# A change to a kernel

A Trainium2 kernel in raw Bass. Each change is traced through the code before it is run; then its result is given, and at the end why.

## The inputs

From the reference program:

~~~python
kernel_name = 'mk_perceiver_d1_seqx_r2_348fa1'
~~~

The reference program's inputs, by name, type and shape:

~~~text
x: float32 [32, 32, 512]
ctx_768: float32 [32, 257, 384]
L0_xattn_ln1_g: float32 [512]
L0_xattn_ln1_b: float32 [512]
L0_xattn_ln2_g: float32 [384]
L0_xattn_ln2_b: float32 [384]
L0_xattn_Wq: float32 [512, 512]
L0_xattn_bq: float32 [512]
L0_xattn_Wk: float32 [384, 512]
L0_xattn_bk: float32 [512]
L0_xattn_Wv: float32 [384, 512]
L0_xattn_bv: float32 [512]
L0_xattn_Wo: float32 [512, 512]
L0_xattn_bo: float32 [512]
L0_attn_Wq: float32 [512, 512]
L0_attn_bq: float32 [512]
L0_attn_Wk: float32 [512, 512]
L0_attn_bk: float32 [512]
L0_attn_Wv: float32 [512, 512]
L0_attn_bv: float32 [512]
L0_attn_Wo: float32 [512, 512]
L0_attn_bo: float32 [512]
L0_ffn_gate_w: float32 [8, 512]
L0_ffn_balance_bias: float32 [8]
L0_ffn_w1: float32 [8, 1024, 512]
L0_ffn_w2: float32 [8, 512, 1024]
~~~

## The kernel

This version passes the check below. Parts that the changes do not touch are left out, as marked.

~~~python
from contextlib import ExitStack
import numpy as np
import concourse.bass as bass
from concourse import mybir
F32 = mybir.dt.float32
F16 = mybir.dt.float16
I32 = mybir.dt.int32
U32 = mybir.dt.uint32
ALU = mybir.AluOpType
ACT = mybir.ActivationFunctionType
AX = mybir.AxisListType
ds = bass.ds
P = 128
B, L, D = 32, 32, 512
KEYS, DC = 257, 384
KC, CC = D // P, DC // P
TOK = B * L
TILES = TOK // P
PAIRS = TILES // 2
BT = P // L
HEADS, HD = 16, 32
E, EH = 8, 1024
HC = EH // P
# ... lines 24 to 29 left out
ROW = D + 8
C_TOKEN, C_G1, C_E1, C_G2, C_E2 = range(D, D + 5)
W2_AT = KC * EH
EXPERT = KC * EH + HC * D
# ... lines 34 to 36 left out
PIECE = EXPERT // W_PIECES
ROW_SLOTS = 2
CHOSEN = 4096.0
ROUTED = ((0, TILES - 4), (TILES - 4, TILES - 2), (TILES - 2, TILES))
# ... lines 41 to 51 left out
for _name, _width in (("before", P), ("low", E * E), ("tile_no", 32), ("steps", E * STEPS), ("places", ON_CHIP * P)):
# ... lines 53 to 75 left out
rotated k_exp sv_ps sv ss_ps softmax_step s_sub s_exp s_pT p_cols ao_ps ao_hi ao_lo sy_ps x_post x_plus_sbo
ln4_ve ln4_rstd xf xf_hi xf_lo xfT_ps xfT z_ps z out_init
route rt_sel hot rt_cnt_ps rt_exp rt_slots rt_map zrow_fill zrow xs_zero rows_set scattered
xg_in0 xg_in1 fields xgT_ps xgT0 xgT turning h_ps h h_hi h_lo hT_ps0 hT_ps1 hT0 hT1 y2_ps y2 gate_parts gate idx scat added out_spare
finished staged w_hi w1_lo w2_lo""".split()
def program(nc, t_in, out):
    with ExitStack() as ctx:
# ... lines 83 to 89 left out
        xs_dram = nc.dram_tensor("routed_rows", (E * TOK + P, ROW), F32).ap()
# ... lines 91 to 98 left out
        wbuf = sb("wbuf", [P, 2 * EXPERT])
# ... lines 100 to 131 left out
        c = Carve(wbuf, 0, EXPERT)
# ... lines 133 to 137 left out
        c = Carve(wbuf, EXPERT, 2 * EXPERT)
        wqT, wkT = c.take(KC, D), c.take(KC, KW)
        c = Carve(wbuf, EXPERT, 2 * EXPERT)
        swq, swk, swv, swo = c.take(KC, D), c.take(KC, D), c.take(KC, D), c.take(KC, D)
        c = Carve(wbuf, KC * DC + CC * D, EXPERT)
        swq16, swk16 = (c.take(KC * D).bitcast(F16).rearrange("p (a k d) -> p a k d", a=2, k=KC) for _ in range(2))
        swv16 = (c.take(KC * D // 2).bitcast(F16).rearrange("p (k d) -> p k d", k=KC),
                 wbuf[:, EXPERT:EXPERT + KC * D // 2].bitcast(F16).rearrange("p (k d) -> p k d", k=KC))
        swo16 = wbuf[:, EXPERT + 2 * KC * D:EXPERT + 3 * KC * D].bitcast(F16).rearrange("p (a k d) -> p a k d", a=2, k=KC)
# ... lines 147 to 202 left out
        ln4_n = c.take(2, D)
# ... lines 204 to 206 left out
        xf = shared[:, :].rearrange("p (t r) -> p t r", t=TILES)
        xf16 = shared[:, :].bitcast(F16).rearrange("p (t r) -> p t r", t=TILES)
# ... lines 209 to 218 left out
        emap, emap_cmp, first_of, packed, row_at = c.take(32), c.take(32, E), c.take(32), c.take(32), c.take(32)
# ... lines 220 to 222 left out
        expert0 = wbuf[:, 0:EXPERT]
        c = Carve(ctx_region, 0, 4 * BT * 2 * DC)
        stage = c.take(EXPERT)
# ... lines 226 to 231 left out
        HIGH, LOW = 0, EXPERT
        slot_i = ints[:, 0:2 * TILES].rearrange("p (a t) -> p a t", a=2)
        map_i = ints[:, 16:16 + 160].rearrange("p (a t) -> p a t", a=5)
        idx = ints[:, 176:178]
        tokens = ints[:, 178:180]
        used, last_tile = ints[:, 180:181], ints[:, 181:182]
        xg_in = (s["xg_in0"], s["xg_in1"])
        block = ctx.enter_context(nc.Block())
        def last_of(engine):
            return engine.value_load(last_tile[0:1, :], min_val=E, max_val=SLOT_TILES - 1)
        @block.sync
        def _(sp):
            x_tiles = x[:, :].rearrange("p (t d) -> p t d", t=TILES)
            x_dram = t_in["x"].rearrange("(t p) d -> p t d", p=P)
            def load_w(w, name, sem):
                sp.dma_start(w, t_in[name].rearrange("(k p) e -> p k e", p=P)).then_inc(sem, 16)
            def load_ctx(tile):
                sp.dma_start(
# ... lines 250 to 252 left out
            def load_expert(e, dst):
                for n in range(W_PIECES):
                    if e > 1:
                        sp.wait_ge((s["w1_lo"], s["w2_lo"])[n // 2], 2 * (e - 1) + n % 2 + 1)
                    piece = slice(n * PIECE, (n + 1) * PIECE)
                    sp.dma_start(dst[:, piece], t_in["experts"][e][:, piece]).then_inc(s["staged"], 16)
                    sp.wait_ge(s["staged"], 16 * (e * W_PIECES + n + 1))
            def load_ctxT(tile):
                sp.dma_start(ctxT[:, tile % 2].rearrange("p c b k -> p (c b k)"), t_in["ctxT"][tile]).then_inc(ctxT_in[tile % 2], 16)
            sp.dma_start(ln2_rows, t_in["ln2_rows"]).then_inc(qk_in[0], 16)
            for e in range(KC):
                part = slice(e * P, (e + 1) * P)
                sp.dma_start(wkT[:, e, :], t_in["wkT"][part, :]).then_inc(qk_in[e], 16)
                if e == 1:
                    sp.dma_start(x_tiles[:, 0:2], x_dram[:, 0:2]).then_inc(s["x_in0"], 16)
                sp.dma_start(wqT[:, e, :], t_in["wqT"][part, :]).then_inc(qk_in[e + 1], 16)
            sp.dma_start(cols[:, :], t_in["cols"]).then_inc(s["cols_in"], 16)
            sp.dma_start(consts[:, :], t_in["consts"]).then_inc(s["const_in"], 16)
# ... lines 271 to 273 left out
            sp.dma_start(left_row[0:B, :], t_in["ctx_768"][:, KEYS - 1, :]).then_inc(s["left_in"], 16)
# ... lines 275 to 277 left out
            sp.dma_start(x_tiles[:, 2:4], x_dram[:, 2:4]).then_inc(s["x_in1"], 16)
            load_ctx(2)
            sp.dma_start(rows[:, :], t_in["rows"]).then_inc(s["rows_in"], 16)
            sp.dma_start(token_no[:, :], t_in["token_no"]).then_inc(s["rows_in"], 16)
            load_ctx(3)
            sp.dma_start(x_tiles[:, 4:TILES], x_dram[:, 4:TILES]).then_inc(s["x_in"], 16)
            load_w(gate_w[:, :, :], "gate_wT", s["self_vo_in"])
            sp.dma_start(late_consts[:, :], t_in["late_consts"]).then_inc(s["self_vo_in"], 16)
            for pair in range(1, PAIRS):
                for t in range(2):
                    sp.wait_ge(s["sc_ps"], 2 * pair - 1 + t)
                    load_ctxT(2 * pair + t)
                if pair + 1 < PAIRS:
                    for t in range(2):
                        sp.wait_ge(s["cv_ps"], 2 * pair - 1 + t)
                        load_ctx(2 * pair + 2 + t)
                if pair == 2:
                    sp.wait_ge(s["qkb_ps"], 1)
                    load_w(swq, "swqT", s["self_qk_in"])
                    load_w(swk, "swkT", s["self_qk_in"])
            load_w(swv, "swvT", s["self_vo_in"])
            load_w(swo, "swoT", s["self_vo_in"])
            sp.wait_ge(s["zrow"], 1)
            sp.dma_start(xs_dram.rearrange("(n p) r -> p n r", p=P),
                         zrow[:, None, :].to_broadcast([P, E * TILES + 1, ROW])).then_inc(s["xs_zero"], 16)
# ... lines 303 to 310 stand in the diff
            sp.wait_ge(s["finished"], 1)
        @block.tensor
        def _(pe):
            def transposes(dst, pieces, sem, identity=ident):
                at = 0
                for piece in pieces:
                    n = piece.shape[0]
                    last = nc.tensor.transpose(dst[0:piece.shape[1], at:at + n], piece, identity[0:n, 0:n])
                    at += n
                last.then_inc(sem, 1)
            def queries_T(pair):
                for t in range(2):
                    pe.wait_ge(s["ln2_out"], 2 * pair + t + 1)
                    for k in range(KC):
                        at = k % 2 * 256 + t * P
                        last = nc.tensor.transpose(bank[k // 2][:, at:at + P], xn[:, t, k * P:(k + 1) * P], ident)
                    last.then_inc(s["x1T_ps"], 1)
# ... lines 328 to 502 left out
            def scores(pair):
                pe.wait_ge(s["rotated"], 2 * pair + 2 if pair else 1)
                pe.wait_ge(s["k_exp"], pair + 1)
                for t in range(2):
# ... lines 507 to 512 left out
                    mm.then_inc(s["ss_ps"], 1)
            def choices_before(n):
                lo, hi = ROUTED[n]
                pe.wait_ge(s["rt_sel"], n + 1)
                some = sel[:, lo:hi, :].rearrange("p t e -> p (t e)")
                for b, weights in zip(COUNT_BANKS[n], (late("before"), const("ones"))):
                    nc.tensor.matmul(bank[b][:, lo * E:hi * E], weights, some, start=True, stop=True).then_inc(s["rt_cnt_ps"], 1)
# ... lines 520 to 552 left out
            def features_T(pair):
                pe.wait_ge(s["sv"], min(2 * pair + 4, TILES))
                for t in range(2):
                    pe.wait_ge(s["xf"], 2 * pair + t + 1)
                    transposes(bank[6 + t], [ln4_n[:, t, k * P:(k + 1) * P] for k in range(KC)], s["xfT_ps"])
            def logits(pair):
                if pair + 2 < PAIRS:
                    pe.wait_ge(s["sk"], 2 * pair + 6)
                for t in range(2):
# ... lines 562 to 565 left out
                    mm.then_inc(s["z_ps"], 1)
            asked(0)
            for pair in range(PAIRS):
                last = pair + 1 == PAIRS
# ... lines 570 to 579 left out
                if not last:
                    queries_T(pair + 1)
                context_sums(pair)
                if last:
# ... lines 584 to 594 left out
            for pair in range(PAIRS):
                last = pair + 1 == PAIRS
                if last:
# ... lines 598 to 616 left out
            def first_rows(n, tiles):
                for tile in tiles:
                    pe.wait_ge(s["hot"], tile + 1)
                    pe.wait_ge(s["xf_lo"], tile + 1)
                    for part in range(2):
                        for k in range(KC):
                            at = part * D + k * P
                            mm = nc.tensor.matmul(bank[ROWS_BANK[n] + part][:, k * P:(k + 1) * P], xf16[:, tile, at:at + P],
                                                  hot[:, tile, n * P:(n + 1) * P],
                                                  start=False, stop=(tile == TILES - 1), skip_group_check=True)
                if tile == TILES - 1:
                    mm.then_inc(s["xgT_ps"], 1)
            pe.wait_ge(s["rt_slots"], 1)
            choices_before(1)
            no_rows(0)
            first_rows(0, range(0, ROUTED[0][1]))
            features_T(PAIRS - 1)
# ... lines 634 to 640 stand in the diff
            first_rows(0, range(*ROUTED[2]))
            def first_tile_product():
                at = 2 * EXPERT
                pe.wait_ge(s["rt_slots"], len(ROUTED))
                pe.wait_ge(s["xgT0"], 1)
                for w_part, x_parts in ((HIGH, (0, 1)), (LOW, (0,))):
                    for half in range(2):
                        for k in range(KC):
                            if w_part == LOW:
                                pe.wait_ge(s["w1_lo"], k // 2 + 1)
                            else:
                                pe.wait_ge(s["w_hi"], k // 2 + 1)
                            for x_part in x_parts:
                                column = at + w_part + k * EH + half * 512
                                mm = nc.tensor.matmul(bank[half][:, :], xgT[:, 0, x_part, k * P:(k + 1) * P],
# ... lines 656 to 659 left out
            def experts_of(tile):
                packed = pe.value_load(map_i[0:1, 3, ds(tile, 1)], min_val=0, max_val=16 ** 3 - 1)
                return [(ready, ready % 2 * (2 * EXPERT)) for ready in (packed % 16, packed // 16 % 16, packed // 256)]
            def first_product(tile, b, expert):
                ready, at = expert
                pe.wait_ge(s["w1_lo"], ready * 2)
# ... lines 666 to 673 left out
            def hidden_T(tile):
                for part, cut, done in ((0, s["h_hi"], s["hT_ps0"]), (1, s["h_lo"], s["hT_ps1"])):
                    pe.wait_ge(cut, tile + 1)
                    transposes(bank[2 + part][:, :].bitcast(F16), [h16[:, part, k * P:(k + 1) * P] for k in range(HC)], done, ident16)
            def second_product(tile, b, expert):
                ready, at = expert
                pe.wait_ge(s["w2_lo"], ready * 2)
                pe.wait_ge(s["hT0"], tile + 1)
                pe.wait_ge(s["hT1"], tile + 1)
                for k in range(HC):
                    for h_part, w_part in ((0, HIGH), (0, LOW), (1, HIGH)):
                        mm = nc.tensor.matmul(bank[5 + b][:, :], hT[b][:, h_part, k * P:(k + 1) * P],
                                              w16[:, ds(at + (w_part + W2_AT + k * D), D)],
                                              start=(k == 0 and h_part + w_part == 0), stop=(k == HC - 1 and h_part == 1))
# ... lines 688 to 703 stand in the diff
            act.wait_ge(s["route"], 1)
            nc.scalar.activation(q_bias, neg_half[:, 0:2], ACT.Exp)
            act.wait_ge(s["cols_in"], 16)
            def biased(dst, first, ps_sem, count, bias, sem):
                for n in range(2):
                    act.wait_ge(ps_sem, count + n + 1)
                    for i in range(2):
                        e = 2 * n + i
                        op = scaled(dst[:, e, :], bank[first + n][:, i * 256:i * 256 + 256], 1.0 / W_SCALE, col(bias, e))
                    op.then_inc(sem, 1)
            def scaled(dst, src_, scale, bias):
                return nc.scalar.activation(dst, src_, ACT.Identity, scale=scale, bias=bias)
            def queries_out(pair):
                act.wait_ge(s["x1T_ps"], 2 * pair + 2)
# ... lines 718 to 806 left out
            def turned_out(pair):
                if pair:
                    act.wait_ge(s["ss_ps"], 2 * pair)
# ... lines 810 to 815 left out
            def features_high(pair):
                for t in range(2):
                    tile = 2 * pair + t
                    nc.scalar.copy(xf16[:, tile, 0:D], ln4_n[:, t, :]).then_inc(s["xf_hi"], 1)
                    act.wait_ge(s["x_post"], tile + 1)
                    act.dma_start(out[tile * P:(tile + 1) * P, :], x[:, tile * D:(tile + 1) * D]).then_inc(s["out_init"], 16)
            def gate_exp(n):
                lo, hi = ROUTED[n]
                act.wait_ge(s["z"], hi)
                nc.scalar.activation(sig[:, lo:hi], z[:, lo:hi], ACT.Exp, scale=-1.0).then_inc(s["rt_exp"], 1)
# ... lines 826 to 856 left out
            for pair in range(PAIRS):
                last = pair + 1 == PAIRS
                if last:
# ... lines 860 to 863 left out
                if not last:
                    turned_out(pair + 1)
                if pair and not last:
                    features_out(pair - 1)
                    features_high(pair - 1)
                if last:
# ... lines 870 to 882 left out
                if not last:
                    key_columns(pair + 1)
            def load_rows(tile, b):
                first = act.value_load(map_i[0:1, 4, ds(tile, 1)], min_val=0, max_val=E * TOK)
                act.dma_start(xg[:, b, :], xs_dram[ds(first, P), :]).then_inc(xg_in[b], 16)
            def cut_next_high(tile, pieces):
                new = act.value_load(map_i[0:1, 2, ds(tile, 1)], min_val=0, max_val=1)
                with act.If(new == 1):
                    ready = act.value_load(map_i[0:1, 0, ds(tile, 1)], min_val=1, max_val=E)
                    at = act.value_load(map_i[0:1, 1, ds(tile, 1)], min_val=0, max_val=2 * EXPERT)
                    cut_high(stage, at * -1 + 2 * EXPERT, pieces, ready * (16 * W_PIECES))
# ... lines 894 to 918 left out
            gate_exp(1)
            cut_high(expert0, 2 * EXPERT, (0, 1, 2), 0)
            features_out(PAIRS - 1)
            features_high(PAIRS - 1)
            gate_exp(2)
            cut_high(expert0, 2 * EXPERT, (3,), 0)
            nc.scalar.activation(sc_nb, neg_half[:, 0:2], ACT.Silu)
            def first_rows_out(n, sem, step):
                act.wait_ge(s["xgT_ps"], n + 1)
                for part in range(2):
                    op = nc.scalar.copy(xgT[:, n, part, :], bank[ROWS_BANK[n] + part][:, :])
                op.then_inc(sem, step)
            first_rows_out(0, s["xgT0"], 1)
            silu(0)
# ... lines 933 to 942 stand in the diff
                with act.If(i * 2 < last):
                    for u in (1, 2):
                        hidden(i * 2 + u, u % 2, i * 16 + u * 16)
                        cut_next_high(i * 2 + (u - 1), (2, 3))
                        cut_next_high(i * 2 + u, (0, 1))
                        hidden_copy(i * 2 + u, u % 2)
                        gated(i * 2 + (u - 1), (u - 1) % 2)
            gated(last, 0)
        @block.vector
        def _(dve):
            steps = {"norm_step": 0, "softmax_step": 0, "max_step": 0, "route": 0}
            def count(op, name, wait=True):
                op.then_inc(s[name], 1)
                steps[name] += 1
# ... lines 957 to 962 left out
            def norm_mean(stats_, mv_, ve_, ve_sem, n):
                for i in range(n):
                    count(nc.vector.bn_aggr(mv_[:, i, :], stats_[:, i, :]), "norm_step", wait=(i == n - 1))
                nc.vector.tensor_scalar(ve_, mv_[:, :, 1], EPS, None, ALU.add).then_inc(ve_sem, 1)
            def normalise(dst, src, mean, inverse):
                return nc.vector.tensor_scalar(dst, src, mean, inverse, ALU.subtract, ALU.mult)
# ... lines 969 to 988 left out
            def fold(e):
# ... lines 990 to 995 left out
                nc.vector.scalar_tensor_tensor(key_w, wk_sum[:, e:e + 1].to_broadcast([P, DC]), -1.0 / DC, key_w, ALU.mult,
                                               ALU.add).then_inc(s["folded"], 1)
            def value_bias():
# ... lines 999 to 1003 left out
                nc.vector.tensor_tensor(bv_total, bv_total, cols[:, COLS["bv"]], ALU.add).then_inc(s["bv_step"], 1)
# ... lines 1005 to 1007 left out
            def query_second(pair):
# ... lines 1009 to 1013 left out
                nc.vector.tensor_scalar(ve2, ve2, EPS, None, ALU.add).then_inc(s["ln2_ve"], 1)
# ... lines 1015 to 1024 left out
            def queries_low(pair):
                dve.wait_ge(s["x1_hi"], pair + 1)
                nc.vector.tensor_tensor(x1[:, 1], x1T, x1[:, 0], ALU.subtract).then_inc(s["x1_lo"], 1)
            def values_low(k):
                dve.wait_ge(s["m2_hi"], k + 1)
                nc.vector.scalar_tensor_tensor(m2[:, 1, k, :], bank[(6, 7, 3)[k]][:, :], ln2_g_scaled[:, k:k + 1], m2[:, 0, k, :],
                                               ALU.mult, ALU.subtract).then_inc(s["m2_lo"], 1)
            def context_max(pair):
                dve.wait_ge(s["q_bias"], pair + 1)
                for t in range(2):
# ... lines 1035 to 1040 left out
                    count(nc.vector.tensor_tensor(sc_u[:, one], sc_max[:, one], q_bias[:, one], ALU.add), "max_step")
                    nc.vector.tensor_scalar(sc_nb[:, one], q_bias[:, one], sc_u[:, one], X_SCALE, ALU.subtract, ALU.mult)\
# ... lines 1043 to 1064 left out
            def context_residual(pair, tiles=(0, 1)):
                for t in tiles:
                    tile = 2 * pair + t
                    dve.wait_ge(s["y_ps"], tile + 1)
                    nc.vector.scalar_tensor_tensor(x_at(tile), bank[6 + t][:, :], 1.0 / W_SCALE, x_at(tile), ALU.mult, ALU.add)\
                        .then_inc(s["x_new"], 1)
            def sums_low(pair):
                for t in range(2):
                    dve.wait_ge(s["x2a_hi"], 2 * pair + t + 1)
                    tile_at = slice(t * P, (t + 1) * P)
                    nc.vector.tensor_tensor(x2a[:, 1, :, tile_at], bank[4 + t][:, 0:DC].rearrange("p (k t) -> p k t", k=CC),
                                            x2a[:, 0, :, tile_at], ALU.subtract).then_inc(s["x2a_lo"], 1)
# ... lines 1077 to 1089 left out
            def normalised_low(pair):
                for t in range(2):
                    dve.wait_ge(s["xnT"], 2 * pair + t + 1)
                    tile_at = slice(t * P, (t + 1) * P)
                    nc.vector.tensor_tensor(xnT[:, 1, :, tile_at], bank[t][:, :].rearrange("p (k t) -> p k t", k=KC),
                                            xnT[:, 0, :, tile_at], ALU.subtract).then_inc(s["xnT_lo"], 1)
            def cut_self_low(n):
                dve.wait_ge(s["sw_hi"], n + 1)
                w, (high, low_part) = self_weights[n]
                nc.vector.scalar_tensor_tensor(low_part, w, W_SCALE, high, ALU.mult, ALU.subtract).then_inc(s["sw_lo"], 1)
# ... lines 1100 to 1107 left out
            nc.vector.tensor_tensor(two_rows[:, :], ident[0:64, 0:1].to_broadcast([64, P]), ident[0:64, 32:33].to_broadcast([64, P]),
                                    ALU.add)
# ... lines 1110 to 1115 left out
            for d in range(KC):
                dve.wait_ge(s["m1_hi"], d + 1)
                nc.vector.scalar_tensor_tensor(m1[:, 1, d, :], bank[2 + d][:, 0:DC], W_SCALE, m1[:, 0, d, :], ALU.mult, ALU.subtract)\
# ... lines 1119 to 1124 left out
            nc.vector.tensor_reduce(bias_total, bias_terms, AX.X, ALU.add).then_inc(s["bias_const"], 1)
# ... lines 1126 to 1128 left out
            nc.vector.tensor_tensor(bias16[:, 1, :], bias_of[:, 0:KC], bias16[:, 0, :], ALU.subtract).then_inc(s["left_bias"], 1)
# ... lines 1130 to 1139 left out
            for pair in range(PAIRS):
# ... lines 1141 to 1144 left out
                if pair == 0:
# ... lines 1146 to 1149 left out
                    nc.vector.tensor_tensor(bo, bank[5][0:64, :], bo, ALU.add).then_inc(s["bvo"], 1)
# ... lines 1151 to 1155 left out
                    nc.vector.scalar_tensor_tensor(bo16[32:64, :], row("bo")[32:64, :], W_SCALE, bo16[32:64, :],
                                                   ALU.mult, ALU.subtract).then_inc(s["bvo"], 1)
# ... lines 1158 to 1206 left out
            def join(pair, n):
# ... lines 1208 to 1210 left out
                nc.vector.tensor_tensor(buf, buf, sw, ALU.add).then_inc(s["rotated"], 1)
            def attended_low(pair):
                for t in range(2):
                    dve.wait_ge(s["ao_hi"], 2 * pair + t + 1)
                    for k in range(KC):
                        op = nc.vector.scalar_tensor_tensor(ao[:, 1, t, k, :], bank[2 + t][:, k * P:(k + 1) * P], col("sbv", k),
                                                            ao[:, 0, t, k, :], ALU.add, ALU.subtract)
                    op.then_inc(s["ao_lo"], 1)
            by_head = [P, HEADS, L]
            def softmax(pair):
                for t in range(2):
                    tile = 2 * pair + t
                    dve.wait_ge(s["ss_ps"], tile + 1)
                    scores = bank[t][:, :].rearrange("p (h l) -> p h l", l=L)
                    count(nc.vector.tensor_reduce(s_max[:, t, :], scores, AX.X, ALU.max), "softmax_step")
                    nc.vector.tensor_tensor(by_place(soft[:, t, :]), scores, s_max[:, t, :, None].to_broadcast(by_head),
                                            ALU.subtract).then_inc(s["s_sub"], 1)
                for t in range(2):
                    tile = 2 * pair + t
                    dve.wait_ge(s["s_exp"], tile + 1)
                    count(nc.vector.tensor_reduce(s_sum[:, t, :], by_place(soft[:, t, :]), AX.X, ALU.add), "softmax_step")
# ... lines 1232 to 1237 left out
            def last_stats(pair):
                for t in range(2):
# ... lines 1240 to 1242 left out
                    nc.vector.scalar_tensor_tensor(x_at(tile), bank[4 + t][:, :], 1.0 / W_SCALE, x_at(tile), ALU.mult, ALU.add)\
                        .then_inc(s["x_post"], 1)
                    dve.wait_ge(s["x_post"], tile + 1)
                    count(nc.vector.bn_stats(stats[:, t, :], x_at(tile)), "norm_step", wait=(t == 1))
                    if pair + 2 == PAIRS and t == 0:
                        choose_experts(0)
                    if pair + 1 == PAIRS and t == 0:
                        mark(0)
                norm_mean(stats, mv, ve, s["ln4_ve"], 2)
                if pair + 2 == PAIRS:
                    choose_scores(0)
            def last_scale(pair):
                dve.wait_ge(s["ln4_rstd"], pair + 1)
                if pair:
# ... lines 1257 to 1268 stand in the diff
                    dve.wait_ge(s["z_ps"], tile + 1)
                    nc.vector.tensor_tensor(z[:, tile, :], bank[LOGIT_BANK[pair] + t][:, 0:E], row("balance"), ALU.add)\
                        .then_inc(s["z"], 1)
            tt, ts = nc.vector.tensor_tensor, nc.vector.tensor_scalar
            def then(op):
                count(op, "route")
            def choose_rank(n):
                lo, hi = ROUTED[n]
                tiles, some = hi - lo, slice(lo, hi)
                dve.wait_ge(s["z"], hi)
                full = [P, tiles, E, E]
                apart, tied = cmp_a[:, 0:tiles], cmp_b[:, 0:tiles]
                apart_flat, tied_flat = (a.rearrange("p t a b -> p t (a b)") for a in (apart, tied))
                then(tt(apart, z[:, some, None, :].to_broadcast(full), z[:, some, :, None].to_broadcast(full), ALU.subtract))
                then(nc.vector.scalar_tensor_tensor(tied_flat, apart_flat, 0.0, low[:, None, :].to_broadcast([P, tiles, E * E]),
                                                    ALU.is_equal, ALU.mult))
                then(nc.vector.scalar_tensor_tensor(apart_flat, apart_flat, 0.0, tied_flat, ALU.is_gt, ALU.add))
                then(nc.vector.tensor_reduce(rank[:, some], apart, AX.X, ALU.add))
                ts(sel[:, some], rank[:, some], 2.0, None, ALU.is_lt).then_inc(s["rt_sel"], 1)
            def choose_experts(n):
                lo, hi = ROUTED[n]
                tiles, some = hi - lo, slice(lo, hi)
                ts(chosen[:, 0, some], rank[:, some], 0.0, None, ALU.is_equal)
                then(ts(chosen[:, 1, some], rank[:, some], 1.0, None, ALU.is_equal))
                then(tt(picked[:, :, some], chosen[:, :, some],
                        late("tile_no")[:, None, None, 1:E + 1].to_broadcast([P, 2, tiles, E]), ALU.mult))
                then(nc.vector.tensor_reduce(fields_at(some, C_E1), picked[:, :, some], AX.X, ALU.add))
            def choose_scores(n):
                lo, hi = ROUTED[n]
                tiles, some = hi - lo, slice(lo, hi)
                dve.wait_ge(s["rt_exp"], n + 1)
                then(ts(sig[:, some], sig[:, some], 1.0, None, ALU.add))
                then(nc.vector.reciprocal(sig[:, some], sig[:, some]))
                then(tt(picked[:, :, some], chosen[:, :, some], sig[:, None, some, :].to_broadcast([P, 2, tiles, E]), ALU.mult))
                then(nc.vector.tensor_reduce(gate_of_token[:, :, some], picked[:, :, some], AX.X, ALU.add))
            def choose_gates(n):
                lo, hi = ROUTED[n]
                tiles, some = hi - lo, slice(lo, hi)
                then(nc.vector.scalar_tensor_tensor(gate_sum[:, some], gate_of_token[:, 0, some], 1e-6, gate_of_token[:, 1, some],
                                                    ALU.add, ALU.add))
                then(nc.vector.reciprocal(gate_sum[:, some], gate_sum[:, some]))
                then(nc.vector.scalar_tensor_tensor(fields_at(some, C_G1), gate_of_token[:, :, some], 1.0 / W_SCALE,
                                                    gate_sum[:, None, some].to_broadcast([P, 2, tiles]), ALU.mult, ALU.mult))
            def fields_at(some, first):
                return xf[:, some, first:first + 3:2].rearrange("p t n -> p n t")
            def place(n):
                lo, hi = ROUTED[n]
                within, whole = COUNT_BANKS[n]
                some = slice(lo, hi)
                dve.wait_ge(s["rt_cnt_ps"], 2 * n + 2)
                for tile in range(lo, hi):
                    then(tt(base[:, tile + 1, :], bank[whole][:, tile * E:(tile + 1) * E], base[:, tile, :], ALU.add))
                then(tt(slot[:, some], bank[within][:, lo * E:hi * E].rearrange("p (t e) -> p t e", e=E), base[:, some, :], ALU.add))
            def mark(n):
                lo, hi = ROUTED[n]
                some = slice(lo, hi)
                dve.wait_ge(s["rt_sel"], n + 1)
                then(nc.vector.scalar_tensor_tensor(hot_at[:, some], sel[:, some, 0], -CHOSEN, slot[:, some, 0], ALU.mult, ALU.add))
                for tile in range(lo, hi):
                    ts(hot[:, tile, :], late("places"), hot_at[:, tile:tile + 1], None, ALU.is_equal).then_inc(s["hot"], 1)
            def slots_out(n):
                lo, hi = ROUTED[n]
                some = slice(lo, hi)
                then(tt(picked[:, :, some], chosen[:, :, some], slot[:, None, some, :].to_broadcast([P, 2, hi - lo, E]), ALU.mult))
                then(nc.vector.tensor_reduce(slot_f[:, :, some], picked[:, :, some], AX.X, ALU.add))
                nc.vector.tensor_copy(slot_i[:, :, some], slot_f[:, :, some]).then_inc(s["rt_slots"], 1)
            def tiles_of_experts():
                nc.vector.memset(first_of[:, 0:1], 1.0)
                by_step = [P, E, STEPS]
                then(tt(over, base[:, TILES, :, None].to_broadcast(by_step),
                        late("steps").rearrange("p (e n) -> p e n", e=E), ALU.is_gt))
                then(nc.vector.tensor_reduce(ntile, over, AX.X, ALU.add))
                then(tt(ahead_tmp, ntile[:, None, :].to_broadcast([P, E, E]), low.rearrange("p (a b) -> p a b", a=E), ALU.mult))
                then(nc.vector.tensor_reduce(ahead, ahead_tmp, AX.X, ALU.add))
                tt(used, ahead[:, E - 1:E], ntile[:, E - 1:E], ALU.add)
                ts(skipped, ntile, -float(P), float(TOK), ALU.mult, ALU.add)
# ... lines 1345 to 1361 stand in the diff
                    dve.wait_ge(s["w_hi"], before + (n + 1))
                    piece = slice(n * PIECE, (n + 1) * PIECE)
                    nc.vector.scalar_tensor_tensor(w16[:, ds(at + (LOW + n * PIECE), PIECE)], src_[:, piece], W_SCALE,
                                                   w16[:, ds(at + (HIGH + n * PIECE), PIECE)], ALU.mult, ALU.subtract)\
                        .then_inc((s["w1_lo"], s["w2_lo"])[n // 2], 1)
            low = late("low")
            dve.wait_ge(s["self_vo_in"], 4 * 16)
            then(ts(base[:, 0, :], late("tile_no")[:, 0:E], float(TOK), None, ALU.mult))
            turn(0, 0)
            join(0, 0)
            turn(0, 1)
            normalised_low(1)
            join(0, 1)
            cut_self_low(3)
            for pair in range(PAIRS):
                last = pair + 1 == PAIRS
                softmax(pair)
                if last:
# ... lines 1380 to 1382 left out
                if not last:
# ... lines 1384 to 1391 left out
                    logits_out(pair - 1)
                if pair + 2 < PAIRS:
                    turn_cos(pair + 1, 0)
                if last:
                    choose_rank(1)
                    place(0)
                    slots_out(0)
                attended_low(pair)
                if pair + 2 < PAIRS:
                    normalised_low(pair + 2)
                    turn_sin(0)
                if pair + 2 == PAIRS:
                    choose_rank(0)
                last_stats(pair)
# ... lines 1406 to 1423 stand in the diff
            def cut_next_low(tile, pieces):
                new = dve.value_load(map_i[0:1, 2, ds(tile, 1)], min_val=0, max_val=1)
                with dve.If(new == 1):
                    ready = dve.value_load(map_i[0:1, 0, ds(tile, 1)], min_val=1, max_val=E)
                    at = dve.value_load(map_i[0:1, 1, ds(tile, 1)], min_val=0, max_val=2 * EXPERT)
                    cut_low(stage, at * -1 + 2 * EXPERT, pieces, ready * W_PIECES)
            def fields_from(row_, b):
                nc.vector.tensor_copy(tokens[:, b:b + 1], row_[:, 0:1].bitcast(I32)).then_inc(s["fields"], 1)
                nc.vector.tensor_copy(fields[:, b, :], row_[:, C_G1 - C_TOKEN:C_E2 + 1 - C_TOKEN]).then_inc(s["fields"], 1)
            def rows_fields(tile, b, landed):
                dve.wait_ge(s["idx"], tile - 1)
                dve.wait_ge(xg_in[b], landed)
                fields_from(xg[:, b, D:ROW], b)
            def cut_hidden(tile):
                dve.wait_ge(s["h"], tile * 2 + 2)
                nc.vector.tensor_copy(h16[:, 0, :], h).then_inc(s["h_hi"], 1)
                dve.wait_ge(s["h_hi"], tile + 1)
                tt(h16[:, 1, :], h, h16[:, 0, :], ALU.subtract).then_inc(s["h_lo"], 1)
            def hidden_copy(tile, b):
                dve.wait_ge(s["hT_ps1"], tile + 1)
                nc.vector.tensor_copy(hT[b][:, 1, :], bank[3][:, :].bitcast(F16)).then_inc(s["hT1"], 1)
            def gate_of(tile, b):
                expert = emap[:, ds(tile, 1)]
                field = {at: fields[:, b, at - C_G1:at - C_G1 + 1] for at in (C_G1, C_E1, C_G2, C_E2)}
                dve.wait_ge(s["fields"], tile * 2 + 2)
                for n, (g_col, e_col) in enumerate(((C_G1, C_E1), (C_G2, C_E2))):
                    op = ts(gates[:, b, n:n + 1], field[e_col], expert, field[g_col], ALU.is_equal, ALU.mult)
                op.then_inc(s["gate_parts"], 1)
                dve.wait_ge(s["gate_parts"], tile + 1)
# ... lines 1453 to 1459 stand in the diff
            cut_low(expert0, 2 * EXPERT, (2, 3), 0)
            hidden_copy(0, 0)
# ... lines 1462 to 1467 stand in the diff
            with dve.Fori(0, (SLOT_TILES - 1) // 2) as i:
                with dve.If(i * 2 < last):
                    for u in (1, 2):
                        rows_fields(i * 2 + (u + 1), (u + 1) % 2, i * 16 + u * 16)
                        cut_hidden(i * 2 + u)
                        cut_next_low(i * 2 + (u - 1), (2, 3))
                        cut_next_low(i * 2 + u, (0, 1))
                        hidden_copy(i * 2 + u, u % 2)
                        gate_of(i * 2 + u, u % 2)
        @block.gpsimd
        def _(pool):
            def inverse_root(name, count, out_, in_, n, parts=P):
                pool.wait_ge(s[f"{name}_ve"], count)
                nc.gpsimd.tensor_tensor(out_, in_, neg_half[0:parts, 0:n], ALU.pow).then_inc(s[f"{name}_rstd"], 1)
# ... lines 1482 to 1508 left out
            def plus_sbo(pair):
                for t in range(2):
                    tile = 2 * pair + t
                    pool.wait_ge(s["ln3_out"], tile + 1)
                    nc.gpsimd.tensor_tensor(x_at(tile), x_at(tile), row("sbo"), ALU.add).then_inc(s["x_plus_sbo"], 1)
            def features_low(pair):
                for t in range(2):
                    tile = 2 * pair + t
                    pool.wait_ge(s["xf_hi"], tile + 1)
                    nc.gpsimd.tensor_tensor(xf16[:, tile, D:2 * D], ln4_n[:, t, :], xf16[:, tile, 0:D], ALU.subtract)\
                        .then_inc(s["xf_lo"], 1)
            pool.wait_ge(s["rotated"], 2)
            plus_sbo(0)
            plus_sbo(1)
            pool.wait_ge(s["y_ps"], TILES)
            pool.wait_ge(s["rows_in"], 32)
            nc.gpsimd.memset(zrow, 0.0).then_inc(s["zrow_fill"], 1)
            pool.wait_ge(s["zrow_fill"], 1)
# ... lines 1527 to 1556 stand in the diff
                if not first:
                    pool.wait_ge(s["scat"], tile * 16)
                pool.sem_inc(s["added"], 1)
                nc.gpsimd.indirect_dma_start(
                    out, bass.IndirectOffsetOnAxis(idx[:, slot_no:slot_no + 1].bitcast(U32), axis=0), y_out[:, slot_no, :], None,
                    compute_op=ALU.add).then_inc(s["scat"], 16)
# ... lines 1563 to 1569 stand in the diff
                with pool.If(i * 2 < last):
                    for u in (1, 2):
                        add_rows(i * 2 + u, u % 2)
            pool.wait_ge(s["scat"], last * 16 + 16)
            pool.wait_ge(xg_in[0], last * 8 + 16)
            pool.wait_ge(xg_in[1], last * 8 + 16)
            pool.sem_inc(s["finished"], 1)
def constants():
    c = np.zeros((P, CONST_W), np.float32)
    p = np.arange(P)
    c[:, CONST["ident"]] = np.eye(P)
    c[:, CONST["ones"]] = 1.0
    half = HD // 2
    theta = np.float32(10000.0) ** (-np.arange(half, dtype=np.float32) / half)
    angle = theta[p % half][:, None] * np.arange(L, dtype=np.float32)[None, :]
# ... lines 1585 to 1639 left out
~~~

## The check

Each version is built for the chip and then run in the instruction-level simulator with its race detector on. The run must end, and the outputs must be finite and agree with the reference within bounds. A version can fail by a data race, a semaphore race, a deadlock, NaN or inf, wrong values, a read of memory that it has not written, or a refusal by the build. The simulator fills memory that was never written with NaN and refuses most reads of bytes that still belong to an earlier tile.

## Change 1, to the kernel above

~~~diff
--- before.py
+++ after.py
@@ -303,8 +303,7 @@
             sp.dma_start(out[TOK:TOK + P, :], zrow[:, 0:D]).then_inc(s["out_spare"], 16)
             sp.wait_ge(s["sv_ps"], TILES)
             load_expert(0, expert0)
-            sp.wait_ge(s["z_ps"], TILES)
-            sp.wait_ge(s["scattered"], 16 * 2 * TILES)
+            sp.wait_ge(s["ss_ps"], TILES)
             for e in range(1, E):
                 load_expert(e, stage)
             sp.wait_ge(s["out_init"], 16 * TILES)
@@ -634,7 +633,6 @@
             pe.wait_ge(s["z"], TILES - 2)
             logits(PAIRS - 1)
             first_rows(0, range(*ROUTED[1]))
-            pe.wait_ge(s["rt_slots"], 2)
             choices_before(2)
             no_rows(1)
             first_rows(1, range(0, 2))
@@ -688,16 +686,16 @@
                 mm.then_inc(s["y2_ps"], 1)
             first_tile_product()
             first_rows(1, range(2, TILES))
-            hidden_T(0)
             pe.wait_ge(s["rt_map"], 1)
             last = last_of(pe)
             with pe.Fori(0, (SLOT_TILES - 1) // 2) as i:
                 with pe.If(i * 2 < last):
                     experts = experts_of(i * 2)
                     for u in (1, 2):
+                        hidden_T(i * 2 + (u - 1))
                         first_product(i * 2 + u, u % 2, experts[u])
                         second_product(i * 2 + (u - 1), (u - 1) % 2, experts[u - 1])
-                        hidden_T(i * 2 + u)
+            hidden_T(last)
             second_product(last, 0, experts_of(last)[0])
         @block.scalar
         def _(act):
@@ -933,10 +931,10 @@
             first_rows_out(1, s["xgT"], 16)
             act.wait_ge(s["scattered"], 16 * 2 * TILES)
             act.dma_start(first_fields, xs_dram[0:ON_CHIP * P, D:ROW].rearrange("(n p) r -> p n r", p=P)).then_inc(xg_in[1], 16)
-            act.wait_ge(s["rt_map"], 1)
+            act.wait_ge(s["rt_map"], 2)
             load_rows(2, 0)
             hidden_copy(0, 0)
-            act.wait_ge(s["w2_lo"], 2)
+            act.wait_ge(s["w1_lo"], 2)
             cut_high(stage, 0, (0, 1), 16 * W_PIECES)
             last = last_of(act)
             with act.Fori(0, (SLOT_TILES - 1) // 2) as i:
@@ -1257,12 +1255,11 @@
                     dve.wait_ge(s["xf_lo"], 2 * pair)
                 for t in range(2):
                     normalise(ln4_n[:, t, :], x_at(2 * pair + t), mv[:, t, 0:1], rstd[:, t:t + 1]).then_inc(s["xf"], 1)
-            def last_features_low():
-                for t in range(2):
-                    tile = TILES - 2 + t
-                    dve.wait_ge(s["xf_hi"], tile + 1)
-                    nc.vector.tensor_tensor(xf16[:, tile, D:2 * D], ln4_n[:, t, :], xf16[:, tile, 0:D], ALU.subtract)\
-                        .then_inc(s["xf_lo"], 1)
+            def last_features_low(t):
+                tile = TILES - 2 + t
+                dve.wait_ge(s["xf_hi"], tile + 1)
+                nc.vector.tensor_tensor(xf16[:, tile, D:2 * D], ln4_n[:, t, :], xf16[:, tile, 0:D], ALU.subtract)\
+                    .then_inc(s["xf_lo"], 1)
             def logits_out(pair):
                 for t in range(2):
                     tile = 2 * pair + t
@@ -1345,17 +1342,18 @@
                 by_tile = [P, 32, E]
                 then(tt(emap_cmp, ahead[:, None, :].to_broadcast(by_tile), late("tile_no")[:, :, None].to_broadcast(by_tile), ALU.is_le))
                 then(nc.vector.tensor_reduce(emap, emap_cmp, AX.X, ALU.add))
+                ts(last_tile, used, 1, 1, ALU.logical_shift_right, ALU.logical_shift_left)
+                then(nc.vector.scalar_tensor_tensor(packed[:, 0:31], emap[:, 1:32], 16.0, emap[:, 0:31], ALU.mult, ALU.add))
+                nc.vector.scalar_tensor_tensor(map_i[:, 3, 0:30], emap[:, 2:32], 256.0, packed[:, 0:30], ALU.mult, ALU.add)\
+                    .then_inc(s["rt_map"], 1)
             def map_of_tiles():
                 then(tt(emap_cmp[:, :, 1:E], emap_cmp[:, :, 1:E], skipped[:, None, 0:E - 1].to_broadcast([P, 32, E - 1]), ALU.mult))
                 then(nc.vector.tensor_reduce(row_at, emap_cmp[:, :, 1:E], AX.X, ALU.add))
                 nc.vector.tensor_copy(map_i[:, 0, :], emap)
-                nc.vector.scalar_tensor_tensor(packed[:, 0:31], emap[:, 1:32], 16.0, emap[:, 0:31], ALU.mult, ALU.add)
                 tt(first_of[:, 1:32], emap[:, 1:32], emap[:, 0:31], ALU.is_gt)
                 then(nc.vector.scalar_tensor_tensor(row_at, late("tile_no"), float(P), row_at, ALU.mult, ALU.add))
                 ts(map_i[:, 4, :], row_at, float(E * TOK), None, ALU.min)
-                ts(last_tile, used, 1, 1, ALU.logical_shift_right, ALU.logical_shift_left)
                 ts(map_i[:, 1, :], map_i[:, 0, :], 1, int(np.log2(2 * EXPERT)), ALU.bitwise_and, ALU.logical_shift_left)
-                nc.vector.scalar_tensor_tensor(map_i[:, 3, 0:30], emap[:, 2:32], 256.0, packed[:, 0:30], ALU.mult, ALU.add)
                 nc.vector.scalar_tensor_tensor(map_i[:, 2, :], emap, E - 0.5, first_of, ALU.is_lt, ALU.mult).then_inc(s["rt_map"], 1)
             def cut_low(src_, at, pieces, before):
                 for n in pieces:
@@ -1406,18 +1404,20 @@
                 if pair + 2 < PAIRS:
                     join(pair + 1, 0)
                 last_scale(pair)
+            place(1)
+            mark(1)
             choose_experts(1)
             choose_scores(1)
             choose_gates(1)
-            place(1)
-            mark(1)
-            slots_out(1)
-            last_features_low()
             logits_out(PAIRS - 1)
             choose_rank(2)
-            choose_experts(2)
+            slots_out(1)
+            last_features_low(0)
             place(2)
             mark(2)
+            last_features_low(1)
+            cut_low(expert0, 2 * EXPERT, (0,), 0)
+            choose_experts(2)
             choose_scores(2)
             choose_gates(2)
             slots_out(2)
@@ -1453,7 +1453,7 @@
                 tt(gates[:, b, 2:3], gates[:, b, 0:1], gates[:, b, 1:2], ALU.add).then_inc(s["gate"], 1)
                 dve.wait_ge(s["added"], tile + 1)
                 nc.vector.tensor_copy(idx[:, b:b + 1], tokens[:, b:b + 1]).then_inc(s["idx"], 1)
-            cut_low(expert0, 2 * EXPERT, (0, 1), 0)
+            cut_low(expert0, 2 * EXPERT, (1,), 0)
             tiles_of_experts()
             cut_hidden(0)
             map_of_tiles()
@@ -1462,6 +1462,7 @@
             dve.wait_ge(xg_in[1], 16)
             for b in range(ON_CHIP):
                 fields_from(first_fields[:, b, :], b)
+            dve.wait_ge(s["w2_lo"], 2)
             cut_low(stage, 0, (0, 1), W_PIECES)
             gate_of(0, 0)
             last = last_of(dve)
@@ -1527,30 +1528,32 @@
             nc.gpsimd.tensor_copy(zrow[:, C_TOKEN:C_TOKEN + 1].bitcast(I32), token_no[:, TILES:TILES + 1]).then_inc(s["zrow"], 1)
             nc.gpsimd.memset(xf[:, :, C_E2 + 1:ROW], 0.0).then_inc(s["rows_set"], 1)
             nc.gpsimd.tensor_copy(xf[:, :, C_TOKEN].bitcast(I32), token_no[:, 0:TILES]).then_inc(s["rows_set"], 1)
-            def scatter(n, lo, hi):
-                pool.wait_ge(s["xf_lo"], hi)
+            def scatter(n, rows_):
+                pool.wait_ge(s["xf_lo"], ROUTED[n][1])
                 pool.wait_ge(s["rt_slots"], n + 1)
-                for tile in range(lo, hi):
-                    for choice in range(2):
-                        nc.gpsimd.indirect_dma_start(
-                            xs_dram, bass.IndirectOffsetOnAxis(slot_i[:, choice, tile:tile + 1].bitcast(U32), axis=0), xf[:, tile, :], None,
-                        ).then_inc(s["scattered"], 16)
+                for tile, choice in rows_:
+                    nc.gpsimd.indirect_dma_start(
+                        xs_dram, bass.IndirectOffsetOnAxis(slot_i[:, choice, tile:tile + 1].bitcast(U32), axis=0), xf[:, tile, :], None,
+                    ).then_inc(s["scattered"], 16)
+            first_to_store = [(tile, choice) for tile in range(ROUTED[0][1]) for choice in range(2)]
             for pair in range(PAIRS):
-                if pair:
+                if pair and pair + 1 < PAIRS:
                     features_low(pair - 1)
                 if pair + 1 == PAIRS:
                     pool.wait_ge(s["xs_zero"], 16)
                     pool.wait_ge(s["rows_set"], 2)
-                    scatter(0, 0, 1)
+                    scatter(0, first_to_store[0:2])
+                    features_low(pair - 1)
+                    scatter(0, first_to_store[2:3])
                 if pair + 2 < PAIRS:
                     inverse_root("ln3", pair + 3, rstd, ve, 2)
                 inverse_root("ln4", pair + 1, rstd, ve, 2)
                 if pair + 2 < PAIRS:
                     pool.wait_ge(s["xf"], 2 * pair + 2)
                     plus_sbo(pair + 2)
-            scatter(0, 1, ROUTED[0][1])
-            scatter(1, *ROUTED[1])
-            scatter(2, *ROUTED[2])
+            scatter(0, first_to_store[3:])
+            for n in (1, 2):
+                scatter(n, [(tile, choice) for tile in range(*ROUTED[n]) for choice in range(2)])
             def add_rows(tile, slot_no, first=False):
                 pool.wait_ge(s["y2"], tile + 1)
                 pool.wait_ge(s["idx"], tile + 1)
@@ -1563,7 +1566,7 @@
             pool.wait_ge(s["out_init"], 16 * TILES)
             pool.wait_ge(s["out_spare"], 16)
             pool.sem_inc(s["added"], 1)
-            pool.wait_ge(s["rt_map"], 1)
+            pool.wait_ge(s["rt_map"], 2)
             last = last_of(pool)
             add_rows(0, 0, first=True)
             with pool.Fori(0, (SLOT_TILES - 1) // 2) as i:
~~~

### Trace

1. Hunks in order:
   - SP: the waits `z_ps` 8 and `scattered` 256 before `load_expert(1.., stage)` become `ss_ps` 8.
   - PE: `rt_slots` 2 goes from before `choices_before(2)`. `hidden_T` is rotated in the loop.
   - ACT: `rt_map` 1 becomes 2. `w2_lo` 2 becomes `w1_lo` 2 before `cut_high(stage, 0, (0, 1), ...)`.
   - DVE: `last_features_low(t)` is split. `last_tile`, `packed` and `map_i[:, 3]` move into `tiles_of_experts` with a new `rt_map` increment. The routing order changes, `cut_low` piece 0 is earlier, and a `w2_lo` 2 wait is added.
   - Pool: `scatter` takes a list, `features_low(2)` moves between scatters, and `rt_map` becomes 2.

2. SP stage load. `stage` is `c.take(EXPERT)`, 8192 words of the 12288 in `ctx_region` (4·4·2·384). Does something live after `ss_ps` 8 sit in those words? The removed waits covered the end of the logits and all `ln4_n` reads. The region of `ln4_n`, `soft`, `ao` and the transposed features is left out, so the overlap cannot be formed. What is printed: the sequencer first passes `sv_ps` 8 and all four pieces of expert 0, with a `staged` wait after each. This is a delay, not an order. No printed line places a live buffer in the stage, so it stays the main uncertainty.

3. PE without `rt_slots` 2. `choices_before(2)` starts with `pe.wait_ge(s["rt_sel"], n + 1)`, that is 3. Could it write a count bank that `place(1)` still reads? The third `rt_sel` increment is in `choose_rank(2)`, now after `place(1)`, whose operations go through `then`, and followed by further `route` steps. `choose_rank(2)` also waits `z` 8, so the reads of the logit banks in `logits_out(3)` are complete before `no_rows(1)`. `slots_out(1)` and `mark(1)` read only SBUF. The bank order holds.

4. DVE order and deadlock.
   - `place(1)` needs `rt_cnt_ps` 4, from `choices_before(1)`, which needs `rt_sel` 2 and `rt_slots` 1; both come in the last pair iteration.
   - `logits_out(3)` needs `z_ps` 8. PE gets there after `z` 6 and ACT's `features_out(3)`; ACT's cuts of pieces 0 to 2 precede that and wait on loads.
   - `place(2)` needs `rt_cnt_ps` 6. PE must first do `first_rows(0, 4..5)`: `hot` 6 from `mark(1)`, `xf_lo` 6 from Pool. Neither depends on `place(2)`.
   - `last_features_low(0)` needs `xf_hi` 7, and ACT's `features_high(3)` waits only on `x_post`.
   No cycle appears.

5. Data of the reordered routing. `slots_out(1)` reads `chosen[:, :, 4:6]` from `choose_experts(1)` and `slot[:, 4:6]` from `place(1)`. `choose_rank(2)` writes rank and sel for tiles 6 and 7 and the comparison scratch only. `choose_gates(1)` is before `slots_out(1)`, so the row fields stand before `rt_slots` 2 releases `scatter(1)`. For tiles 6 and 7, `choose_gates(2)` likewise precedes `slots_out(2)`.

6. Early `cut_low(expert0, 2 * EXPERT, (0,), 0)`. PIECE is 12288-independent: 8192/4 = 2048. It writes fp16 elements from 3·8192 for 2048, words EXPERT+4096 to EXPERT+5119. `swo16` starts at EXPERT + 2·4·512 = EXPERT+4096, the same words. Are its reads finished? `last_stats(3)` reads the output projection in `bank[4 + t]` and is far ahead in DVE order; the wait there is in left-out lines, yet the product for tile 7 must be complete for the `x_post` on which the chain to `z` 8 rests. The `w_hi` 1 wait covers the high part. The words are free.

7. Pool. The list has 8 entries, used as [0:2], [2:3], [3:]; with 4 + 4 that is 16 scatters, 256 increments, matching `16 * 2 * TILES`. `features_low` runs for pairs 0 and 1 in trips 1 and 2, and pair 2 in trip 3, after `scatter(0, first_to_store[0:2])`, which waits `xf_lo` 4 and `rt_slots` 1. Could `rt_slots` 1 need `xf_lo` 6? `slots_out(0)` is before `last_stats(3)`. `last_scale(3)`, the `xf_lo` 6 waiter, is after it. So no loop, and `ln4_n` is not overwritten early. That same wait puts DVE's increments 7 and 8 of `xf_lo` after Pool's six, so the mixed producers cannot satisfy a wait wrongly.

8. `rt_map`. `used` is written two `then` steps before `ts(last_tile, ...)`. `packed` is under `then` before `map_i[:, 3, 0:30]` reads it. `last_tile` is older than that `then` too, so the increment publishes both. PE at `rt_map` 1 loads only `last_tile` and row 3. Later DVE writes touch rows 0, 1, 2 and 4, which are disjoint bytes. ACT and Pool wait for 2. In `map_of_tiles`, `map_i[:, 0]` and `first_of` are followed by the `row_at` `then` before their readers.

9. ACT on `w1_lo` 2. `cut_high(stage, 0, (0, 1))` writes fp16 0 to 4095, words 0 to 2047, which is expert 0 piece 0. Later high pieces 2 and 3 write words 2048 to 4095, piece 1. `w1_lo` 2 says the lows of pieces 0 and 1 have been cut, so no unread source is hit. DVE's low half writes words from 4096, pieces 2 and 3; `dve.wait_ge(s["w2_lo"], 2)` closes that on DVE itself, and its `w_hi` waits follow ACT's reads.

10. PE loop. Before: T0, then [F1 S0 T1 F2 S1 T2], then S(last). After: [T0 F1 S0 T1 F2 S1], then T(last), S(last). The instruction order is the same, with `last` even. The new place of T0 is behind `rt_map` 1, which DVE raises in `tiles_of_experts` before `cut_hidden(0)`; nothing before it needs `hT_ps1`. No hang.

11. SP refill. `load_expert(2)` waits `w1_lo` 3 for piece 0, which is the low cut of expert 1's piece 0, itself behind `w_hi`. The stage is not refilled early.

12. Weighing. Every handoff visible in the changed lines has a closing wait. The riskiest new access is the DMA into `stage` after `ss_ps` 8. Printed lines bound it only by the end of the scores and the expert 0 load, and the region map is unseen. If it fails, a data race there would come first. The forecast is a pass, with that reservation.

Verdict before the run: it passes the check (chance of passing: 69 in 100).

### Result

The version passed the check. It also gave the right result on a Trainium2 chip.

## Why change 1 passed

A near version failed with a data race:

~~~text
RaceCondition: Single-core race (core 0)
WRITE(wbuf) without proper synchronization with prior op READ(wbuf) which is DVE instruction #608, but this WRITE is only synchronized with DVE instructions through #607.
Prior Instruction I-4991 : DVE TensorScalarPtr wait:S[w_hi]>=3 out=[dt.float16@wbuf_set+28672:[[32768, 128], [1, 2048]]] in=[dt.float32@wbuf_set+4096:[[16384, 128], [1, 2048]], 256, dt.float16@wbuf_set+20480:[[32768, 128], [1, 2048]]] op0=AluOpType.mult reverse0=False op1=AluOpType.subtract reverse1=False apply_transpose=False is_tensor_scalar_addr=False is_scalar_tensor_tensor=True is_tensor_tensor_scan=False negate_second_output=False  update:S[w2_lo]++1
[cut]
~~~

From that version to this one:

~~~diff
--- before.py
+++ after.py
@@ -1463,4 +1463,5 @@
             for b in range(ON_CHIP):
                 fields_from(first_fields[:, b, :], b)
+            dve.wait_ge(s["w2_lo"], 2)
             cut_low(stage, 0, (0, 1), W_PIECES)
             gate_of(0, 0)
~~~

The riskiest place is `w_hi`'s old chain. Expert 0's fp32 piece 2 occupies `wbuf` words 4096 to 6143. `cut_low(stage, 0, (0, 1), W_PIECES)` writes fp16 elements 8192 to 12287, the same words. Both instructions are on DVE.

In the kernel before the change, ACT's `act.wait_ge(s["w2_lo"], 2)` came before its stage cut, and DVE's `w_hi` waits carried that order back. The change makes ACT wait for `w1_lo` 2, which covers only pieces 0 and 1. That suffices for ACT's own write of words 0 to 2047, but no longer covers DVE's write. `dve.wait_ge(s["w2_lo"], 2)` restores it.

The near version lacks only that line. Its message names the prior read: `wbuf_set+4096`, 2048 fp32, `wait:S[w_hi]>=3`, update `w2_lo`, which is expert 0's piece 2. The writer is cut off; it is likely the stage's first low cut, since ACT's writes of expert 1's high half stay below word 4096.

The deciding rule is read from the message and the one-line repair together, since the message as printed does not name the writer's engine: a DVE write over an earlier DVE read needs a wait or an explicit drain, as queue order is not accepted. Of same-engine data hazards on DVE, the Trainium skill measures a missing wait only for read-after-write. Whether the near version does harm on a chip is not run.

The trace in hindsight. The forecast was right. Step 9 decided it: `w1_lo` 2 covers ACT's words 0 to 2047, and "closes that on DVE itself" names the line whose absence raced. It did not say that the old ACT wait had protected DVE through `w_hi`. Step 12 called the DMA into `stage` riskiest, while the near run failed at the `wbuf` write.

Steps 2 and 12 rested on the left-out region map, step 3 on the unprinted count banks, and step 6 partly on left-out lines of `last_stats`. The pass settles these for the checker: no race at the earlier stage load, the `swo16` words or the count banks. The message confirms the piece length of 2048.

To carry over. When one engine's wait is weakened, check which other engine was ordered through it, including that engine's writes over its own earlier reads in an aliased buffer, and whether a direct wait replaces the lost chain.
